# A change to a kernel

A Trainium2 kernel in raw Bass. Each change is traced through the code before it is run; then its result is given, and at the end why.

## The inputs

The reference program's inputs, by name, type and shape:

~~~text
x: float32 [4, 256, 256]
ctx_2048: float32 [4, 1601, 256]
mask_BxSx4224_bf0: bool [4, 256, 528]
L0_xattn_wq: float32 [256, 256]
L0_xattn_wk: float32 [256, 256]
L0_xattn_wv: float32 [256, 256]
L0_xattn_wo: float32 [256, 256]
L0_ffn_gate_w: float32 [32, 256]
L0_ffn_Wg: float32 [32, 256, 96]
L0_ffn_Wu: float32 [32, 256, 96]
L0_ffn_Wd: float32 [32, 96, 256]
L0_ffn_cWg: float32 [16, 256, 128]
L0_ffn_cWu: float32 [16, 256, 128]
L0_ffn_cWd: float32 [16, 128, 256]
L1_xattn_Wq: float32 [256, 2048]
L1_xattn_Wk: float32 [256, 512]
L1_xattn_Wv: float32 [256, 512]
L1_xattn_Wo: float32 [2048, 256]
L1_xattn_q_norm_w: float32 [128]
L1_xattn_k_norm_w: float32 [128]
L1_ffn_w_gate: float32 [1024, 256]
L1_ffn_w_up: float32 [1024, 256]
L1_ffn_w_down: float32 [256, 1024]
L1_ffn_ln_weight: float32 [1024]
~~~

## The kernel

This version passes the check below. Parts that the changes do not touch are left out, as marked.

~~~python
from contextlib import ExitStack
import concourse.bass as bass
from concourse import mybir
ALU = mybir.AluOpType
ACT = mybir.ActivationFunctionType
AX = mybir.AxisListType
F32 = mybir.dt.float32
F32R = mybir.dt.float32r
BF16 = mybir.dt.bfloat16
U32 = mybir.dt.uint32
P = 128
BANK = 512
HI, LO = 0, 1
PARTS = [(HI, HI), (HI, LO), (LO, HI)]
LN_EPS = 1e-5
class Signal:
    def __init__(self, sem, per_round, before=0):
        self.sem, self.per_round, self.before = sem, per_round, before
    def level(self, rnd, k):
        return rnd * self.per_round + (self.before + k)
# ... lines 21 to 29 left out
    def counted(self, name, per_round, before=0):
        return Signal(self.sem(name), per_round, before)
def f32(ap):
    return ap.bitcast(F32)
def cached_attention(nc, x_sb, eye, half_power, x, kv_cache, wq, wk, wv, wo):
    B, S, D = x.shape
# ... lines 36 to 47 left out
    with ExitStack() as ctx:
        r = Room(nc, ctx, "ca")
        sb, ps, sem, counted = r.sb, r.ps, r.sem, r.counted
# ... lines 51 to 95 left out
        w_in = sem("w_in")
# ... lines 97 to 119 left out
        def _(sp):
            sp.dma_start(x_sb[:, :, :], x.rearrange("b (t p) d -> p (b t) d", p=P)).then_inc(x_in, 16)
            for n, src in enumerate((wq, wk, wv, wo)):
                sp.dma_start(w_raw[:, n, :, :], src.rearrange("(c p) d -> p c d", p=P)).then_inc(w_in, 16)
            sp.wait_ge(cleared, 3)
            with sp.Fori(0, B) as b:
                sp.wait_ge(v_lo.sem, v_lo.level(b, 0))
                sp.wait_ge(exped.sem, exped.level(b, 0))
                row = kv_cache[bass.ds(b, 1), :, :]
                sp.dma_start(cache[:, 0:FULL, :],
                             row[:, 0:FULL * P, :].rearrange("b (t p) d -> p (b t) d", p=P)
                             ).then_inc(cache_in.sem, 16)
                sp.dma_start(cache[0:REST, FULL, :], row[:, FULL * P:KV, :].rearrange("b p d -> p (b d)")
                             ).then_inc(cache_in.sem, 16)
        @block.gpsimd
        def _(pool):
# ... lines 136 to 140 left out
            with pool.Fori(0, B) as b:
# ... lines 142 to 145 left out
                nc.gpsimd.tensor_tensor(v[:, LO, 0:KT, :], cache[:, :, :], f32(v[:, HI, 0:KT, :]),
                                        ALU.subtract).then_inc(v_lo.sem, 1)
        @block.scalar
        def _(act):
            for n in range(4):
                act.wait_ge(w_turned, n + 1)
                nc.scalar.activation(w[:, n, HI, :, :], ps_s[:, n, :].rearrange("p (c e) -> p c e", c=DC), ACT.Copy
# ... lines 153 to 156 left out
            with act.Fori(0, B) as b:
                def move_hi(m):
                    act.wait_ge(ready.sem, ready.level(b, m + 1))
                    src, dst = moves[m]
                    nc.scalar.activation(dst(HI), src, ACT.Copy).then_inc(hi.sem, 1)
                for m in range(M_CACHE):
                    move_hi(m)
                nc.scalar.activation(v[:, HI, 0:KT, :], cache[:, :, :], ACT.Copy).then_inc(v_hi.sem, 1)
# ... lines 165 to 174 left out
        def _(dve):
            dve.wait_ge(x_in, 16)
            for n in range(4):
                dve.wait_ge(w_hi, n + 1)
                nc.vector.tensor_tensor(w[:, n, LO, :, :], ps_s[:, n, :].rearrange("p (c e) -> p c e", c=DC), f32(w[:, n, HI, :, :]),
                                        ALU.subtract).then_inc(w_lo, 1)
            dve.sem_inc(lo.sem, 1)
            dve.sem_inc(added.sem, 1)
            with dve.Fori(0, B) as b:
                def move_lo(m):
                    dve.wait_ge(hi.sem, hi.level(b, m + 1))
                    src, dst = moves[m]
                    nc.vector.tensor_tensor(dst(LO), src, f32(dst(HI)), ALU.subtract).then_inc(lo.sem, 1)
# ... lines 188 to 198 left out
                for t in range(QT):
                    nc.vector.tensor_scalar(xn[:, t, :], x_sb[:, bass.ds(b * QT + t, 1), :]
                                            .rearrange("p a d -> p (a d)"), mean_var[:, t, 0:1],
                                            rstd[:, t:t + 1], ALU.subtract, ALU.mult).then_inc(xn_ready.sem, 1)
# ... lines 203 to 224 left out
        def _(pe):
            pe.wait_ge(w_in, 64)
# ... lines 227 to 233 left out
            with pe.Fori(0, B) as b:
                def free(m):
                    pe.wait_ge(lo.sem, lo.level(b, m + 1))
                def product(out, lhs, rhs, first, last):
                    for n, (a, c) in enumerate(PARTS):
                        mm = nc.tensor.matmul(out, lhs(a), rhs(c), start=first and n == 0, stop=last and n == 2)
# ... lines 240 to 314 left out
def experts(nc, x_sb, eye, half_power, gate_w, wg, wu, wd, cwg, cwu, cwd):
    TT, D = x_sb.shape[1], x_sb.shape[2]
    T = TT * P
    E = gate_w.shape[0]
    I = wg.shape[2]
# ... lines 320 to 330 left out
    with ExitStack() as ctx:
        r = Room(nc, ctx, "ex")
        sb, ps, sem, counted = r.sb, r.ps, r.sem, r.counted
# ... lines 334 to 403 left out
        def _(sp):
            sp.dma_start(gate[:, :], gate_w).then_inc(gate_in, 16)
            def load(i, u):
                n = width[u]
                gu = raw[u][:, 0:2 * DC * n].rearrange("p (m c i) -> p m c i", m=2, c=DC)
                for m, src in enumerate(((wg, wu), (wg, wu), (cwg, cwu))[u]):
                    e = 2 * i + u if u < 2 else i
                    sp.dma_start(gu[:, m, :, :], src[bass.ds(e, 1), :, :].rearrange("e (p c) i -> p (e c) i", p=P)
                                 ).then_inc(raw_in[u].sem, 16)
                src = (wd, wd, cwd)[u]
                sp.dma_start(raw[u][0:n, 2 * DC * n:2 * DC * n + D],
                             src[bass.ds(e, 1), :, :].rearrange("e i d -> (e i) d")).then_inc(raw_in[u].sem, 16)
            sp.wait_ge(cleared, 2)
            for u in range(U):
                load(0, u)
            def ahead(i):
                for u in range(U):
                    sp.wait_ge(w_lo[u].sem, w_lo[u].level(i, 0))
                    load(i, u)
            with sp.Fori(1, ROUNDS) as i:
                ahead(i)
        @block.gpsimd
        def _(pool):
# ... lines 427 to 432 left out
            def w_low(i, u):
                pool.wait_ge(w_hi[u].sem, w_hi[u].level(i, 1))
                nc.gpsimd.tensor_tensor(w[u][:, LO, :], raw[u][:, :], f32(w[u][:, HI, :]), ALU.subtract
# ... lines 436 to 438 left out
            def body(i, first, last):
                for u in range(U):
                    n = width[u]
                    for h in range(HALVES):
                        pool.wait_ge(a_hi.sem, a_hi.level(i, u * HALVES + h + 1))
                        nc.gpsimd.tensor_tensor(aT[u][0:n, LO, h * BANK:(h + 1) * BANK], act_gu[0:n, h, :],
                                                f32(aT[u][0:n, HI, h * BANK:(h + 1) * BANK]), ALU.subtract
                                                ).then_inc(a_lo.sem, 1)
                    slot, at = turn(i, u)
                    if not (last and u > 0):
# ... lines 449 to 451 left out
        def _(act):
            for m in range(HALVES * DC + 1):
                act.wait_ge(turned, m + 1)
                src, dst = turned_moves[m]
                nc.scalar.activation(dst(HI), src, ACT.Copy).then_inc(turned_hi, 1)
            act.wait_ge(above_ready, 1)
            nc.scalar.activation(top_exp[:, :, :], above[:, :, :], ACT.Exp).then_inc(exp_ready, 1)
            def w_high(i, u, waits):
# ... lines 460 to 462 left out
                nc.scalar.activation(w[u][:, HI, :], raw[u][:, :], ACT.Copy).then_inc(w_hi[u].sem, 1)
            w_high(0, 0, False)
            w_high(0, 1, False)
            def body(i, first, last):
                for u in range(U):
# ... lines 468 to 473 left out
                    for h in range(HALVES):
# ... lines 475 to 477 left out
                        nc.scalar.activation(aT[u][0:n, HI, h * BANK:(h + 1) * BANK], act_gu[0:n, h, :], ACT.Copy
                                             ).then_inc(a_hi.sem, 1)
                    slot, at = turn(i, u)
                    if not (last and u > 0):
# ... lines 482 to 484 left out
        def _(dve):
# ... lines 486 to 493 left out
            for t in range(TT):
                nc.vector.tensor_scalar(xn[:, t, :], x_sb[:, t, :], mean_var[:, t, 0:1], rstd[:, t:t + 1],
                                        ALU.subtract, ALU.mult).then_inc(xn_ready, 1)
            for m in range(HALVES * DC + 1):
                dve.wait_ge(turned_hi, m + 1)
                src, dst = turned_moves[m]
                nc.vector.tensor_tensor(dst(LO), src, f32(dst(HI)), ALU.subtract).then_inc(turned_lo, 1)
# ... lines 501 to 513 left out
            nc.vector.tensor_tensor(above[:, :, :], top[:, :, 0:TOP], top[:, :, 0:1].broadcast_to([P, TT, TOP]),
                                    ALU.subtract).then_inc(above_ready, 1)
# ... lines 516 to 540 left out
            def body(i, first, last):
# ... lines 542 to 560 left out
        def _(pe):
            def product(out, lhs, rhs, first, last):
                for n, (a, c) in enumerate(PARTS):
                    mm = nc.tensor.matmul(out, lhs(a), rhs(c), start=first and n == 0, stop=last and n == 2)
# ... lines 565 to 608 left out
            def body(i, first, last):
# ... lines 610 to 613 left out
                    elif not first:
                        down(i - 1, U - 1, False)
            rounds(pe, body)
            down(ROUNDS - 1, U - 1, False)
def grouped_attention(nc, x_sb, eye, half_power, encoder, wq, wk, wv, wo, q_norm_w, k_norm_w):
    TT, D = x_sb.shape[1], x_sb.shape[2]
    B, KV, _ = encoder.shape
    QT = TT // B
    S = QT * P
    DH = q_norm_w.shape[0]
    G = wk.shape[1] // DH
    HG = wq.shape[1] // (G * DH)
    DC = D // P
    FULL = KV // P
    REST = KV - FULL * P
    KT = FULL + 1
    COLS_EVEN = KV + KV % 2
    NB = -(-KV // BANK)
    RMS_EPS = 1e-6
    STEPS = HG * QT
    KVJ = (KT + 1) // 2
    ENCJ = 6 + DC
    TB = 3
    K_EARLY = 8
    WQ, WKV, WO = DC * HG * DH, DC * 2 * DH, HG * D
    assert DH == P and DC == 2 and QT == 2 and HG == 4 and G == 4 and NB == 4 and FULL == 12
    HALF = 2 * BANK
    key_tiles = [range(0, 4), range(4, 8), range(8, 12), range(12, 13)]
    JOBS = len(key_tiles)
    RING = ("xT", "encT", "q", "kv", "qT", "kT", "pT", "y")
    ROW = [("encT", m, G) for m in (0, 3, 1, 4, 2, 5, 6, 7)]
    def step_plan(n, last):
        g, s = n // STEPS, n % STEPS
        turn = [("pT", (n - 1) * JOBS + k, 0) for k in range(JOBS)] if 1 <= n <= STEPS * G else []
        more, to = [], g + 1
        if n < STEPS * G and not (last and g == G - 1):
            more = {0: [("q", 0, to), ("q", 1, to), ("q_eps", 0, to)],
                    1: [("q_scale", 0, to)],
                    2: [("kv", 0, to), ("kv", 1, to), ("kv", 2, to)],
                    3: [("qT", 0, to), ("qT", 1, to)],
                    4: [("kv", 3, to), ("k_eps", 0, to), ("kv", 4, to)],
                    5: [("k_scale", 0, to), ("kT", 0, to), ("kT", 1, to)],
                    6: [("kv", 5, to), ("kv", 6, to), ("k_eps", 1, to)],
                    7: [("k_scale", 1, to), ("kT", 2, to), ("kT", 3, to)]}[s]
        if s == 4 and 0 < g < G:
            more = [("y", g - 1, 0)] + more
        if not last:
            more = more + {(G - 2, 5): [("norm", 0, G)], (G - 2, 6): ROW[:2], (G - 2, 7): [("xT", 0, G)] + ROW[2:4],
                           (G - 1, 0): ROW[4:6], (G - 1, 1): ROW[6:]}.get((g, s), [])
        out = []
        while turn or more:
            if turn:
                out.append(turn.pop(0))
            if more:
                out.append(more.pop(0))
        return out
    PROLOGUE = ([("norm", 0, 0)] + [("encT", m, 0) for m in range(ENCJ)] + [("xT", 0, 0)]
                + [("q", 0, 0), ("q", 1, 0), ("q_eps", 0, 0)] + [("kv", j, 0) for j in range(4)]
                + [("k_eps", 0, 0), ("q_scale", 0, 0)] + [("kv", j, 0) for j in range(4, KVJ)]
                + [("k_eps", 1, 0), ("qT", 0, 0), ("qT", 1, 0), ("k_scale", 0, 0), ("kT", 0, 0), ("kT", 1, 0),
# ... lines 674 to 680 stand in the diff
    def places(entries):
        at, n, a = {}, 0, 0
        for e in entries:
            if e[0] in RING:
                a += e[0] != "y"
                at[e] = (n, a)
                n += 1
        return at, n, a
    pro_at, PRO, PRO_ACT = places(PROLOGUE)
    body_at, BODY, BODY_ACT = places([e for p in plans[False] for e in p])
    last_at, _, _ = places([e for p in plans[True] for e in p])
    assert BODY % TB == 0
    with ExitStack() as ctx:
        r = Room(nc, ctx, "ga")
        sb, ps, sem, counted = r.sb, r.ps, r.sem, r.counted
        w_in_raw = sb("w_in_raw", [P, WQ + WKV])
        w_in = sb("w_in", [P, 2, WQ + WKV], F32R)
        w_out_raw = sb("w_out_raw", [P, WO])
        w_out = sb("w_out", [P, 2, WO], F32R)
        norm_w = sb("norm_w", [P, 2])
        qk_w = sb("qk_w", [P, 1])
        fence = sb("fence", [P, 1])
        enc = sb("enc", [P, KT, D])
        encT = sb("encT", [P, 2, DC, COLS_EVEN], F32R)
        stats = sb("stats", [P, QT, 6])
        mean_var = sb("mean_var", [P, QT, 2])
        var_eps = sb("var_eps", [P, QT])
        rstd = sb("rstd", [P, QT])
        hT = sb("hT", [P, 2, DC, S], F32R)
        q_sq = sb("q_sq", [P, QT * HG])
        q_sq_eps = sb("q_sq_eps", [P, QT * HG])
        q_scale = sb("q_scale", [P, QT * HG])
        k_sq = sb("k_sq", [P, KT])
        k_sq_eps = sb("k_sq_eps", [P, KT])
        k_scale = sb("k_scale", [P, KT])
        qn = sb("qn", [P, QT, HG * DH])
        xn = qn[:, :, 0:D]
        kn = sb("kn", [P, KT, DH])
        qT = [sb(f"qT{i}", [P, 2, HG, S], F32R) for i in range(2)]
        kT = [sb(f"kT{i}", [P, 2, COLS_EVEN], F32R) for i in range(2)]
        v = [sb(f"v{i}", [P, 2, KT, DH], F32R) for i in range(2)]
        probs = [sb(f"probs{i}", [P, KV]) for i in range(2)]
        bank_max = sb("bank_max", [P, NB])
        neg_max = sb("neg_max", [P, 2])
        half_sum = sb("half_sum", [P, 2, 2])
        row_sum = sb("row_sum", [P, 1])
        inv_sum = sb("inv_sum", [P, 4])
        inv_rows = sb("inv_rows", [P, S])
        out_n = sb("out_n", [P, S])
        pT = sb("pT", [P, 2, KT, S], F32R)
        oT = sb("oT", [P, 2, HG, S], F32R)
        ps_s = ps("ps_s", [P, NB, BANK])
        ps_t = ps("ps_t", [P, TB, BANK])
        ps_m = ps("ps_m", [P, 2, S])
        cleared = sem("cleared")
        norm_in = sem("norm_in")
        qk_ready = sem("qk_ready")
# ... lines 738 to 745 stand in the diff
        stat = counted("stat", 4)
        var_ready = counted("var_ready", 1)
        rstd_ready = counted("rstd_ready", 1)
        xn_ready = counted("xn_ready", 1)
        q_eps = counted("q_eps", 1)
        q_scaled = counted("q_scaled", 1)
        q_normed = counted("q_normed", 1)
        k_eps = counted("k_eps", 2)
        k_scaled = counted("k_scaled", 2)
        k_normed = counted("k_normed", 2)
        full = counted("full", BODY, before=PRO)
        read = counted("read", BODY_ACT, before=PRO_ACT)
        empty = counted("empty", BODY, before=PRO)
        scores = counted("scores", N_STEPS * NB)
        maxed = counted("maxed", N_STEPS)
        neg_ready = counted("neg_ready", N_STEPS)
        exped = counted("exped", 2 * N_STEPS)
        summed = counted("summed", N_STEPS)
        inverted = counted("inverted", N_STEPS)
        UNITS = N_STEPS // QT
        out_ready = counted("out_ready", UNITS)
        inv_here = counted("inv_here", UNITS)
        out_here = counted("out_here", UNITS)
        out_hi = counted("out_hi", UNITS)
        out_lo = counted("out_lo", UNITS)
        block = ctx.enter_context(nc.Block())
        class Rows:
            def __init__(self, b, last):
                self.b, self.last, self.at = b, last, last_at if last else body_at
            def place(self, e):
                return self.at[e][0]
            def bank(self, e):
                return (self.at[e][0] + PRO) % TB
            def full(self, e):
                return full.sem, full.level(self.b, self.at[e][0] + 1)
            def read(self, e):
                return read.sem, read.level(self.b, self.at[e][1])
            def empty(self, e):
                return empty.sem, empty.level(self.b, self.at[e][0] + 1)
            def before(self, e):
                return empty.sem, empty.level(self.b, self.at[e][0] - TB + 1)
        class Start(Rows):
            def __init__(self):
                self.b, self.last, self.at = 0, False, pro_at
            def bank(self, e):
                return self.at[e][0] % TB
            def full(self, e):
                return full.sem, self.at[e][0] + 1
            def read(self, e):
                return read.sem, self.at[e][1]
            def empty(self, e):
                return empty.sem, self.at[e][0] + 1
            def before(self, e):
                return empty.sem, self.at[e][0] - TB + 1
        def rows(eng, body):
            with eng.Fori(0, B - 1) as b:
                body(b, False)
            body(B - 1, True)
        def enc_block(m):
            return [(4 * (m % 3) + k, m // 3) for k in range(4)] if m < 6 else [(FULL, m - 6)]
        def kv_tiles(j):
            tiles = range(2 * j, min(2 * j + 2, KT))
            return tiles, P if tiles[-1] < FULL else REST
        def ring_parts(e, bank, p):
            kind, m, _ = e
            src = ps_t[:, bank, :]
            if kind == "xT":
                return src.rearrange("p (c s) -> p c s", c=DC), lambda s: hT[:, s, :, :]
            if kind == "encT":
                if m < 6:
                    at = 4 * (m % 3) * P
                    return src, lambda s: encT[:, s, m // 3, at:at + 4 * P]
                return src[:, 0:REST], lambda s: encT[:, s, m - 6, FULL * P:KV]
            if kind == "qT":
                return (src.rearrange("p (h s) -> p h s", h=HG),
                        lambda s: qT[p][:, s, :, m * P:(m + 1) * P])
            if kind == "kT":
                a = key_tiles[m][0] * P
                n = P * len(key_tiles[m]) if m < JOBS - 1 else REST
                return src[:, 0:n], lambda s: kT[p][:, s, a:a + n]
            step, k = m // JOBS, m % JOBS
            t, a, n = step % QT, key_tiles[k][0], len(key_tiles[k])
            top = P if a < FULL else REST
            return (src[0:top, 0:n * P].rearrange("p (k s) -> p k s", k=n),
                    lambda s: pT[0:top, s, a:a + n, t * P:(t + 1) * P])
        @block.sync
        def _(sp):
            sp.dma_start(norm_w[:, 0:1], q_norm_w.rearrange("(p a) -> p a", a=1)).then_inc(norm_in, 16)
            sp.dma_start(norm_w[:, 1:2], k_norm_w.rearrange("(p a) -> p a", a=1)).then_inc(norm_in, 16)
            sp.wait_ge(cleared, 5)
            def load_encoder(b):
                row = encoder[bass.ds(b, 1), :, :]
                sp.dma_start(enc[:, 0:FULL, :], row[:, 0:FULL * P, :].rearrange("b (t p) d -> p (b t) d", p=P)
# ... lines 839 to 848 stand in the diff
                                 ).then_inc(w_in_in.sem, 16)
            def load_out(g):
                sp.dma_start(w_out_raw[:, :].rearrange("p (h d) -> p h d", h=HG),
# ... lines 852 to 861 stand in the diff
                    load_encoder(b + 1)
                for g in range(G):
# ... lines 864 to 870 stand in the diff
            rows(sp, body)
        @block.gpsimd
        def _(pool):
            nc.gpsimd.memset(kn[:, FULL, :], 0.0).then_inc(cleared, 1)
            nc.gpsimd.memset(k_sq[:, FULL:KT], 1.0).then_inc(cleared, 1)
# ... lines 876 to 884 stand in the diff
                if kind == "norm":
                    pool.wait_ge(var_ready.sem, var_ready.level(b, 1))
                    nc.gpsimd.tensor_tensor(rstd[:, :], var_eps[:, :], half_power[:, 0:QT], ALU.pow
                                            ).then_inc(rstd_ready.sem, 1)
                if kind == "q_eps":
                    pool.wait_ge(q_eps.sem, q_eps.level(n, 1))
                    nc.gpsimd.tensor_tensor(q_scale[:, :], q_sq_eps[:, :], half_power[:, 0:QT * HG], ALU.pow
                                            ).then_inc(q_scaled.sem, 1)
                if kind == "k_eps":
                    a, z = ((0, K_EARLY), (K_EARLY, KT))[m]
# ... lines 895 to 904 stand in the diff
                    for e in plans[last][n]:
                        small(e, b + 1, b * G + e[2])
                    if n >= 4 and n % 2 == 0:
                        u = (n - 4) // 2
# ... lines 909 to 926 stand in the diff
                    return
                act.wait_ge(*rows_.full(e))
                bank = rows_.bank(e)
                if kind == "q":
                    for h in range(HG):
                        last_one = nc.scalar.activation(qn[:, m, h * DH:(h + 1) * DH],
                                                        ps_t[:, bank, h * DH:(h + 1) * DH], ACT.Square,
                                                        accum_out=q_sq[:, m * HG + h:m * HG + h + 1])
                elif kind == "kv":
                    tiles, top = kv_tiles(m)
                    src = ps_t[0:top, bank, 0:len(tiles) * 2 * DH].rearrange("p (t m d) -> p t m d", m=2, d=DH)
                    for i, tile in enumerate(tiles):
                        nc.scalar.activation(kn[0:top, tile, :], src[:, i, 0, :], ACT.Square,
                                             accum_out=k_sq[0:top, tile:tile + 1])
                    last_one = nc.scalar.activation(v[p][0:top, HI, tiles[0]:tiles[-1] + 1, :], src[:, :, 1, :],
                                                    ACT.Copy)
                else:
                    src, dst = ring_parts(e, bank, p)
# ... lines 945 to 956 stand in the diff
                    if k == 0:
                        act.wait_ge(neg_ready.sem, neg_ready.level(b, n + 1))
                    a, z = ((0, HALF), (HALF, KV))[k]
                    nc.scalar.activation(probs[n % 2][:, a:z],
                                         ps_s[:, :, :].rearrange("p n m -> p (n m)")[:, a:z], ACT.Exp,
                                         bias=neg_max[:, n % 2:n % 2 + 1],
                                         accum_out=half_sum[:, n % 2, k:k + 1]).then_inc(exped.sem, 1)
                for n in range(N_STEPS + DRAIN):
                    g, s = n // STEPS, n % STEPS
                    plan = plans[last][n]
                    u = (n - 4) // 2
                    with_out = n >= 4 and n % 2 == 0
                    if with_out:
                        act.wait_ge(out_ready.sem, out_ready.level(b, u + 1))
                        nc.scalar.activation(inv_rows[:, :], ps_m[:, 1, :], ACT.Copy
                                             ).then_inc(inv_here.sem, 1)
                    jobs = [e for e in plan if e[0] in RING and e[0] != "y"]
                    a, z = EXP_AT
                    for e in jobs[:a]:
                        ring(row, e, e[2] % 2)
                    if n < N_STEPS:
                        exp(n, 0)
                    for e in jobs[a:z]:
                        ring(row, e, e[2] % 2)
                    if n < N_STEPS:
                        exp(n, 1)
                    for e in jobs[z:]:
                        ring(row, e, e[2] % 2)
                    if with_out:
                        act.wait_ge(out_here.sem, out_here.level(b, u + 1))
# ... lines 987 to 995 stand in the diff
                        nc.scalar.activation(w_out[:, HI, :], w_out_raw[:, :], ACT.Copy).then_inc(w_out_hi.sem, 1)
            rows(act, body)
        @block.vector
        def _(dve):
            dve.wait_ge(norm_in, 32)
            nc.vector.tensor_tensor(qk_w[:, :], norm_w[:, 0:1], norm_w[:, 1:2], ALU.mult).then_inc(qk_ready, 1)
            dve.wait_ge(cleared, 5)
            def norm(b):
                for t in range(QT):
                    nc.vector.bn_stats(stats[:, t, :], x_sb[:, bass.ds(b * QT + t, 1), :]
                                       .rearrange("p a d -> p (a d)")).then_inc(stat.sem, 1)
                dve.wait_ge(stat.sem, stat.level(b, QT))
                nc.vector.memset(fence[:, :], 0.0)
                for t in range(QT):
                    nc.vector.bn_aggr(mean_var[:, t, :], stats[:, t, :]).then_inc(stat.sem, 1)
                dve.wait_ge(stat.sem, stat.level(b, 2 * QT))
                nc.vector.tensor_scalar(var_eps[:, :], mean_var[:, :, 1], LN_EPS, None, ALU.add
                                        ).then_inc(var_ready.sem, 1)
                dve.wait_ge(rstd_ready.sem, rstd_ready.level(b, 1))
                for t in range(QT):
                    last_one = nc.vector.tensor_scalar(xn[:, t, :], x_sb[:, bass.ds(b * QT + t, 1), :]
                                                       .rearrange("p a d -> p (a d)"), mean_var[:, t, 0:1],
                                                       rstd[:, t:t + 1], ALU.subtract, ALU.mult)
                last_one.then_inc(xn_ready.sem, 1)
            def entry(rows_, e, b, b_next, n):
                kind, m, _ = e
                p = e[2] % 2
                if kind == "norm":
                    norm(b_next)
                elif kind == "q_eps":
                    nc.vector.tensor_scalar(q_sq_eps[:, :], q_sq[:, :], DH * RMS_EPS, None, ALU.add
                                            ).then_inc(q_eps.sem, 1)
                elif kind == "q_scale":
                    dve.wait_ge(q_scaled.sem, q_scaled.level(n, 1))
                    heads = qn[:, :, :].rearrange("p t (h d) -> p (t h) d", d=DH)
                    nc.vector.tensor_tensor(heads, heads, q_scale[:, :].unsqueeze(2)
                                            .broadcast_to([P, QT * HG, DH]), ALU.mult).then_inc(q_normed.sem, 1)
                elif kind == "k_eps":
                    a, z = ((0, K_EARLY), (K_EARLY, KT))[m]
                    nc.vector.tensor_scalar(k_sq_eps[:, a:z], k_sq[:, a:z], 1.0 / DH, RMS_EPS, ALU.mult, ALU.add
                                            ).then_inc(k_eps.sem, 1)
                elif kind == "k_scale":
                    a, z = ((0, K_EARLY), (K_EARLY, KT))[m]
                    dve.wait_ge(k_scaled.sem, k_scaled.level(n, m + 1))
                    nc.vector.tensor_tensor(kn[:, a:z, :], kn[:, a:z, :], k_scale[:, a:z].unsqueeze(2)
                                            .broadcast_to([P, z - a, DH]), ALU.mult).then_inc(k_normed.sem, 1)
                elif kind == "y":
                    dve.wait_ge(*rows_.full(e))
                    tokens = x_sb[:, bass.ds(b * QT, QT), :]
                    nc.vector.tensor_tensor(tokens, tokens, ps_t[:, rows_.bank(e), :]
                                            .rearrange("p (t d) -> p t d", t=QT), ALU.add).then_inc(empty.sem, 1)
                else:
                    dve.wait_ge(*rows_.read(e))
                    bank = rows_.bank(e)
                    if kind == "q":
                        ins = nc.vector.tensor_copy(qn[:, m, :], ps_t[:, bank, :])
                    elif kind == "kv":
                        tiles, top = kv_tiles(m)
                        src = ps_t[0:top, bank, 0:len(tiles) * 2 * DH].rearrange("p (t m d) -> p t m d", m=2, d=DH)
                        at = slice(tiles[0], tiles[-1] + 1)
                        nc.vector.tensor_copy(kn[0:top, at, :], src[:, :, 0, :])
                        ins = nc.vector.tensor_tensor(v[p][0:top, LO, at, :], src[:, :, 1, :],
                                                      f32(v[p][0:top, HI, at, :]), ALU.subtract)
                    elif kind == "kT":
                        src, dst = ring_parts(e, bank, p)
                        ins = nc.vector.scalar_tensor_tensor(dst(LO), src, qk_w[:, 0:1], f32(dst(HI)),
                                                             ALU.mult, ALU.subtract)
                    else:
                        src, dst = ring_parts(e, bank, p)
                        ins = nc.vector.tensor_tensor(dst(LO), src, f32(dst(HI)), ALU.subtract)
# ... lines 1066 to 1069 left out
            def body(b, last):
                row = Rows(b, last)
# ... lines 1072 to 1075 left out
                                                           ps_s[:, k, 0:min(BANK, KV - k * BANK)], AX.X, ALU.max)
                    last_one.then_inc(maxed.sem, 1)
                    dve.wait_ge(maxed.sem, maxed.level(b, n + 1))
                    nc.vector.tensor_reduce(neg_max[:, n % 2:n % 2 + 1], bank_max[:, :], AX.X, ALU.max,
                                            negate=True).then_inc(neg_ready.sem, 1)
                def invert(n):
                    dve.wait_ge(exped.sem, exped.level(b, 2 * n + 2))
                    nc.vector.tensor_tensor(row_sum[:, :], half_sum[:, n % 2, 0:1], half_sum[:, n % 2, 1:2],
                                            ALU.add).then_inc(summed.sem, 1)
                    dve.wait_ge(summed.sem, summed.level(b, n + 1))
                    nc.vector.reciprocal(inv_sum[:, n % 4:n % 4 + 1], row_sum[:, :]).then_inc(inverted.sem, 1)
                for n in range(N_STEPS + DRAIN):
                    if n < N_STEPS:
                        largest(n)
                    if 1 <= n <= N_STEPS:
                        invert(n - 1)
                    if n >= 4 and n % 2 == 0:
                        u = (n - 4) // 2
                        dve.wait_ge(inv_here.sem, inv_here.level(b, u + 1))
                        if u:
                            dve.wait_ge(out_lo.sem, out_lo.level(b, u))
                        nc.vector.tensor_tensor(out_n[:, :], ps_m[:, 0, :], inv_rows[:, :], ALU.mult
                                                ).then_inc(out_here.sem, 1)
                    for e in plans[last][n]:
                        entry(row, e, b, b + 1, b * G + e[2])
            rows(dve, body)
        @block.tensor
        def _(pe):
            def product(out, lhs, rhs, first, last):
                for n, (a, c) in enumerate(PARTS):
                    mm = nc.tensor.matmul(out, lhs(a), rhs(c), start=first and n == 0, stop=last and n == 2)
                return mm
            pe.wait_ge(cleared, 5)
            def ring(rows_, e, b_next, n):
                kind, m, _ = e
                if kind not in RING:
                    return
                bank = rows_.bank(e)
                out = ps_t[:, bank, :]
                if rows_.place(e) >= TB or rows_.at is not pro_at:
                    pe.wait_ge(*rows_.before(e))
                if kind == "xT":
                    pe.wait_ge(xn_ready.sem, xn_ready.level(b_next, 1))
                    for c in range(DC):
                        for t in range(QT):
                            mm = nc.tensor.transpose(out[:, (c * QT + t) * P:(c * QT + t + 1) * P],
                                                     xn[:, t, c * P:(c + 1) * P], eye[:, :])
                elif kind == "encT":
                    if m == 0:
                        pe.wait_ge(enc_in.sem, enc_in.level(b_next, 32))
                    for k, (tile, c) in enumerate(enc_block(m)):
                        top = P if tile < FULL else REST
                        at = k * P
                        mm = nc.tensor.transpose(out[:, at:at + top], enc[0:top, tile, c * P:(c + 1) * P],
                                                 eye[0:top, 0:top])
                elif kind == "q":
                    if m == 0:
                        pe.wait_ge(w_in_lo.sem, w_in_lo.level(n, 1))
                        if ("xT", 0, e[2]) in rows_.at:
                            pe.wait_ge(*rows_.empty(("xT", 0, e[2])))
                    for c in range(DC):
# ... lines 1137 to 1142 stand in the diff
                        top = P if tile < FULL else REST
                        for c in range(DC):
                            mm = product(out[0:top, i * 2 * DH:(i + 1) * 2 * DH],
                                         lambda s: encT[:, s, c, tile * P:tile * P + top],
                                         lambda s: w_in[:, s, WQ + c * 2 * DH:WQ + (c + 1) * 2 * DH],
                                         c == 0, c == DC - 1)
                elif kind == "qT":
                    pe.wait_ge(q_normed.sem, q_normed.level(n, 1))
                    for h in range(HG):
                        mm = nc.tensor.transpose(out[:, h * P:(h + 1) * P], qn[:, m, h * DH:(h + 1) * DH], eye[:, :])
                elif kind == "kT":
                    pe.wait_ge(k_normed.sem, k_normed.level(n, 1 if key_tiles[m][-1] < K_EARLY else 2))
                    for k, tile in enumerate(key_tiles[m]):
                        top = P if tile < FULL else REST
                        mm = nc.tensor.transpose(out[:, k * P:k * P + top], kn[0:top, tile, :], eye[0:top, 0:top])
                elif kind == "pT":
                    step, k = m // JOBS, m % JOBS
                    pe.wait_ge(exped.sem, exped.level(rows_.b, 2 * step + k // 2 + 1))
                    for i, tile in enumerate(key_tiles[k]):
                        top = P if tile < FULL else REST
                        mm = nc.tensor.transpose(out[0:top, i * P:(i + 1) * P],
                                                 probs[step % 2][:, tile * P:tile * P + top], eye[:, :])
                elif kind == "y":
                    pe.wait_ge(w_out_lo.sem, w_out_lo.level(rows_.b * G + m, 1))
                    pe.wait_ge(out_lo.sem, out_lo.level(rows_.b, (m + 1) * HG))
                    for t in range(QT):
                        for h in range(HG):
                            mm = product(out[:, t * D:(t + 1) * D], lambda s: oT[:, s, h, t * P:(t + 1) * P],
                                         lambda s: w_out[:, s, h * D:(h + 1) * D], h == 0, h == HG - 1)
                mm.then_inc(full.sem, 1)
            start = Start()
            for e in PROLOGUE:
                ring(start, e, 0, 0)
            def body(b, last):
                row = Rows(b, last)
                def score(n):
                    g, s = n // STEPS, n % STEPS
                    h, t, p = s // QT, s % QT, g % 2
                    for k in range(NB):
                        if s == 0 and k == 0:
                            pe.wait_ge(*(row.empty(("kT", JOBS - 1, g)) if g else (empty.sem, empty.level(b, 0))))
                        if n and k in (0, 2):
                            pe.wait_ge(exped.sem, exped.level(b, 2 * (n - 1) + k // 2 + 1))
                        a, z = k * BANK, min((k + 1) * BANK, COLS_EVEN)
                        mm = product(ps_s[:, k, 0:z - a], lambda s: qT[p][:, s, h, t * P:(t + 1) * P],
                                     lambda s: kT[p][:, s, a:z], True, True)
                        mm.then_inc(scores.sem, 1)
                def weigh(u, k):
                    if k == 0:
                        pe.wait_ge(*row.empty(("pT", (2 * u + 1) * JOBS + JOBS - 1, 0)))
                        if u:
                            pe.wait_ge(out_here.sem, out_here.level(b, u))
                    values = v[u // HG % 2]
                    for tile in key_tiles[k]:
                        top = P if tile < FULL else REST
                        product(ps_m[:, 0, :], lambda s: values[0:top, s, tile, :],
                                lambda s: pT[0:top, s, tile, :], tile == 0, tile == KT - 1)
                def spread(u):
                    pe.wait_ge(inverted.sem, inverted.level(b, 2 * u + 2))
                    for t in range(QT):
# ... lines 1203 to 1207 left out
                for n in range(N_STEPS + DRAIN):
# ... lines 1209 to 1215 left out
                    for e in plans[last][n]:
                        if with_values and e[0] == "pT":
                            weigh(u, e[1] % JOBS)
                        ring(row, e, b + 1, b * G + e[2])
# ... lines 1220 to 1222 left out
def bit_ffn(nc, x_sb, eye, half_power, w_gate, w_up, w_down, ln_weight):
    TT, D = x_sb.shape[1], x_sb.shape[2]
    I = w_gate.shape[0]
# ... lines 1226 to 1234 left out
    with ExitStack() as ctx:
        r = Room(nc, ctx, "bf")
        sb, ps, sem, counted = r.sb, r.ps, r.sem, r.counted
# ... lines 1238 to 1275 left out
        w_in = sem("w_in")
# ... lines 1277 to 1308 left out
        def _(sp):
            for n, src in enumerate((w_gate, w_up, w_down)):
                sp.dma_start(w_raw[:, n, :].rearrange("p (a d) -> p a d", d=src.shape[1]),
                             src.rearrange("(a p) d -> p a d", p=P)).then_inc(w_in, 16)
            sp.dma_start(ln_w[:, :], ln_weight.rearrange("(a i) -> a i", a=1).broadcast_to([P, I])
# ... lines 1314 to 1326 left out
        def _(act):
            act.wait_ge(x_rounded, 1)
            nc.scalar.activation(xq[:, :, :], xn[:, :, :], ACT.Copy, bias=-ROUND).then_inc(x_quantized, 1)
            for n in range(W):
                act.wait_ge(w_clipped, n + 1)
                nc.scalar.activation(w_sign[:, n, :], w_clip[:, n, :], ACT.Copy, bias=-ROUND).then_inc(w_signed, 1)
            with act.Fori(0, TT // TILES) as i:
                for k in range(TILES):
# ... lines 1335 to 1342 left out
                    nc.scalar.activation(hq[k][:, :], h[k][:, :], ACT.Copy, bias=-ROUND).then_inc(quantized.sem, 1)
                    act.wait_ge(turned.sem, turned.level(i, k + 1))
                    nc.scalar.activation(hqT[k][:, :, :].rearrange("p a b -> p (a b)"), ps_t[:, k, :], ACT.Copy
                                         ).then_inc(here.sem, 1)
        @block.vector
        def _(dve):
# ... lines 1349 to 1360 left out
            dve.wait_ge(w_in, 16 * W)
# ... lines 1362 to 1364 left out
            for t in range(TT):
                then(nc.vector.tensor_scalar(xn[:, t, :], x_sb[:, t, :], mean_var[:, t, 0:1], rstd[:, t:t + 1],
                                             ALU.subtract, ALU.mult))
# ... lines 1368 to 1475 left out
def build(nc, x, ctx_2048, wq, wk, wv, wo, gate_w, wg, wu, wd, cwg, cwu, cwd, wq1, wk1, wv1, wo1, qw, kw,
          w_gate, w_up, w_down, ln_weight, out):
    B, S, D = x.shape
    TT = B * S // P
    with ExitStack() as ctx:
# ... lines 1481 to 1498 left out
        with nc.Block() as block:
            @block.sync
            def _(sp):
                sp.dma_start(out.rearrange("b (t p) d -> p (b t) d", p=P), x_sb[:, :, :]).then_inc(stored, 16)
                sp.wait_ge(stored, 16)
# ... lines 1504 to 1522 left out
~~~

## The check

Each version is built for the chip and then run in the instruction-level simulator with its race detector on. The run must end, and the outputs must be finite and agree with the reference within bounds. A version can fail by a data race, a semaphore race, a deadlock, NaN or inf, wrong values, a read of memory that it has not written, or a refusal by the build. The simulator fills memory that was never written with NaN and refuses most reads of bytes that still belong to an earlier tile.

## Change 1, to the kernel above

~~~diff
--- before.py
+++ after.py
@@ -674,7 +674,9 @@
                    ("k_scale", 1, 0), ("kT", 2, 0), ("kT", 3, 0)])
     N_STEPS = STEPS * G
     DRAIN = 3
-    EXP_AT = (1, 2)
+    EXP_AT = (2, 3)
+    IN_PARTS = ((0, WQ), (WQ, WQ + WKV))
+    SPLIT_AT = (1, 7)
     plans = {last: [step_plan(n, last) for n in range(N_STEPS + DRAIN)] for last in (False, True)}
     for last in plans:
         plans[last][-1].append(("y", G - 1, 0))
@@ -738,8 +740,8 @@
         R = B * G
         w_in_in = counted("w_in_in", 48)
         w_out_in = counted("w_out_in", 16)
-        w_in_hi = counted("w_in_hi", 1)
-        w_in_lo = counted("w_in_lo", 1)
+        w_in_hi = counted("w_in_hi", 2)
+        w_in_lo = counted("w_in_lo", 2)
         w_out_hi = counted("w_out_hi", 1)
         w_out_lo = counted("w_out_lo", 1)
         enc_in = counted("enc_in", 32)
@@ -839,10 +841,11 @@
                              ).then_inc(enc_in.sem, 16)
                 sp.dma_start(enc[0:REST, FULL, :], row[:, FULL * P:KV, :].rearrange("b p d -> p (b d)")
                              ).then_inc(enc_in.sem, 16)
-            def load_in(g):
+            def load_q(g):
                 sp.dma_start(w_in_raw[:, 0:WQ].rearrange("p (c e) -> p c e", c=DC),
                              wq.rearrange("(c p) e -> p c e", p=P)[:, :, g * HG * DH:(g + 1) * HG * DH]
                              ).then_inc(w_in_in.sem, 16)
+            def load_kv(g):
                 kv = w_in_raw[:, WQ:WQ + WKV].rearrange("p (c m e) -> p c m e", c=DC, m=2)
                 for m, src in enumerate((wk, wv)):
                     sp.dma_start(kv[:, :, m, :], src.rearrange("(c p) e -> p c e", p=P)[:, :, g * DH:(g + 1) * DH]
@@ -852,10 +855,13 @@
                              wo[g * HG * DH:(g + 1) * HG * DH, :].rearrange("(h p) d -> p h d", p=P)
                              ).then_inc(w_out_in.sem, 16)
             load_encoder(0)
-            load_in(0)
+            load_q(0)
+            load_kv(0)
             load_out(0)
             sp.wait_ge(w_in_lo.sem, 1)
-            load_in(1)
+            load_q(1)
+            sp.wait_ge(w_in_lo.sem, 2)
+            load_kv(1)
             def body(b, last):
                 if not last:
                     sp.wait_ge(full.sem, full.level(b, 0))
@@ -864,7 +870,9 @@
                     n = b * G + g
                     if not (last and g >= G - 2):
                         sp.wait_ge(w_in_lo.sem, w_in_lo.level(n + 1, 1))
-                        load_in((g + 2) % G)
+                        load_q((g + 2) % G)
+                        sp.wait_ge(w_in_lo.sem, w_in_lo.level(n + 1, 2))
+                        load_kv((g + 2) % G)
                     if not (last and g == G - 1):
                         sp.wait_ge(w_out_lo.sem, w_out_lo.level(n, 1))
                         load_out((g + 1) % G)
@@ -876,9 +884,10 @@
             for i in range(2):
                 nc.gpsimd.memset(f32(kT[i][:, :, KV:COLS_EVEN]), 0.0).then_inc(cleared, 1)
             nc.gpsimd.memset(fence[:, :], 0.0).then_inc(cleared, 1)
-            def split_in(n):
-                pool.wait_ge(w_in_hi.sem, w_in_hi.level(n, 1))
-                nc.gpsimd.tensor_tensor(w_in[:, LO, :], w_in_raw[:, :], f32(w_in[:, HI, :]), ALU.subtract
+            def split_in(n, k):
+                pool.wait_ge(w_in_hi.sem, w_in_hi.level(n, k + 1))
+                a, z = IN_PARTS[k]
+                nc.gpsimd.tensor_tensor(w_in[:, LO, a:z], w_in_raw[:, a:z], f32(w_in[:, HI, a:z]), ALU.subtract
                                         ).then_inc(w_in_lo.sem, 1)
             def small(e, b, n):
                 kind, m, _ = e
@@ -895,10 +904,12 @@
                     pool.wait_ge(k_eps.sem, k_eps.level(n, m + 1))
                     nc.gpsimd.tensor_tensor(k_scale[:, a:z], k_sq_eps[:, a:z], half_power[:, 0:z - a], ALU.pow
                                             ).then_inc(k_scaled.sem, 1)
-            split_in(0)
+            split_in(0, 0)
+            split_in(0, 1)
             for e in PROLOGUE:
                 small(e, 0, 0)
-            split_in(1)
+            split_in(1, 0)
+            split_in(1, 1)
             def body(b, last):
                 for n in range(N_STEPS + DRAIN):
                     g, s = n // STEPS, n % STEPS
@@ -909,18 +920,19 @@
                         pool.wait_ge(out_hi.sem, out_hi.level(b, u + 1))
                         nc.gpsimd.tensor_tensor(oT[:, LO, u % HG, :], out_n[:, :], f32(oT[:, HI, u % HG, :]),
                                                 ALU.subtract).then_inc(out_lo.sem, 1)
-                    if s == 7 and g < G and not (last and g >= G - 2):
-                        split_in(b * G + g + 2)
-                    if s == 7 and g < G:
+                    if s in SPLIT_AT and g < G and not (last and g >= G - 2):
+                        split_in(b * G + g + 2, SPLIT_AT.index(s))
+                    if s == 5 and g < G:
                         pool.wait_ge(w_out_hi.sem, w_out_hi.level(b * G + g, 1))
                         nc.gpsimd.tensor_tensor(w_out[:, LO, :], w_out_raw[:, :], f32(w_out[:, HI, :]), ALU.subtract
                                                 ).then_inc(w_out_lo.sem, 1)
             rows(pool, body)
         @block.scalar
         def _(act):
-            def split_in(n):
-                act.wait_ge(w_in_in.sem, w_in_in.level(n, 48))
-                nc.scalar.activation(w_in[:, HI, :], w_in_raw[:, :], ACT.Copy).then_inc(w_in_hi.sem, 1)
+            def split_in(n, k):
+                act.wait_ge(w_in_in.sem, w_in_in.level(n, (16, 48)[k]))
+                a, z = IN_PARTS[k]
+                nc.scalar.activation(w_in[:, HI, a:z], w_in_raw[:, a:z], ACT.Copy).then_inc(w_in_hi.sem, 1)
             def ring(rows_, e, p):
                 kind, m, _ = e
                 if kind not in RING or kind == "y":
@@ -945,12 +957,14 @@
                     scale = qk_w[:, 0:1] if kind == "kT" else 1.0
                     last_one = nc.scalar.activation(dst(HI), src, ACT.Copy, scale=scale)
                 last_one.then_inc(read.sem, 1)
-            split_in(0)
+            split_in(0, 0)
+            split_in(0, 1)
             act.wait_ge(qk_ready, 1)
             start = Start()
             for e in PROLOGUE:
                 ring(start, e, 0)
-            split_in(1)
+            split_in(1, 0)
+            split_in(1, 1)
             def body(b, last):
                 row = Rows(b, last)
                 def exp(n, k):
@@ -987,9 +1001,9 @@
                         if g and u % HG == 0:
                             act.wait_ge(*row.full(("y", g - 1, 0)))
                         nc.scalar.activation(oT[:, HI, u % HG, :], out_n[:, :], ACT.Copy).then_inc(out_hi.sem, 1)
-                    if s == 7 and g < G and not (last and g >= G - 2):
-                        split_in(b * G + g + 2)
-                    if s == 7 and g < G:
+                    if s in SPLIT_AT and g < G and not (last and g >= G - 2):
+                        split_in(b * G + g + 2, SPLIT_AT.index(s))
+                    if s == 5 and g < G:
                         if g:
                             act.wait_ge(*row.full(("y", g - 1, 0)))
                         act.wait_ge(w_out_in.sem, w_out_in.level(b * G + g, 16))
@@ -1137,6 +1151,8 @@
                         mm = product(out, lambda s: hT[:, s, c, m * P:(m + 1) * P],
                                      lambda s: w_in[:, s, c * HG * DH:(c + 1) * HG * DH], c == 0, c == DC - 1)
                 elif kind == "kv":
+                    if m == 0:
+                        pe.wait_ge(w_in_lo.sem, w_in_lo.level(n, 2))
                     if m == 0 and ("encT", ENCJ - 1, e[2]) in rows_.at:
                         pe.wait_ge(*rows_.empty(("encT", ENCJ - 1, e[2])))
                     for i, tile in enumerate(kv_tiles(m)[0]):
~~~

### Trace

1. Hunks in order.
   - `EXP_AT` goes from (1, 2) to (2, 3). `IN_PARTS` (q columns, kv columns) and `SPLIT_AT = (1, 7)` are new.
   - `w_in_hi` and `w_in_lo` go from 1 to 2 per round. `w_in_in` stays at 48.
   - `load_in` becomes `load_q` (one DMA) and `load_kv` (two DMAs) on `w_in_raw`. All three increment `w_in_in`.
   - The sync prologue and body wait for part 1, load q, wait for part 2, load kv.
   - GpSimd `split_in(n, k)` works on column slices, at s 1 and 7. The `w_out` split moves from s 7 to s 5.
   - ScalarE gets the same split, waiting for `(16, 48)[k]`, with the same move of `w_out`.
   - TensorE gets a wait on `w_in_lo.level(n, 2)` at kv job 0.

2. Levels of `w_in_lo`. GpSimd increments in the order (0,0), (0,1), (1,0), (1,1), then (2,0) at g=0 s=1, (2,1) at g=0 s=7, and so on.
   - The values are 1, 2, 3, 4, 5, 6. `level(n, 1)` is 2n+1 and `level(n, 2)` is 2n+2, so the two match part by part.
   - "q" job 0 waits for 2n+1 and kv job 0 for 2n+2, each before the first read of its columns.
   - `w_in_hi` is counted alike on ScalarE. Its second wait, `level(n, k + 1)`, is met only by the second copy.

3. Does the early split at s=1 overwrite q weights still being read?
   - `step_plan` puts ("q", 0, g+1) and ("q", 1, g+1) in step s=0 of group g.
   - ScalarE runs `act.wait_ge(*rows_.full(e))` for both in that step, before `split_in(b*G+g+2, 0)` at s=1. The increment on `full` sits on the last matmul of the job.
   - The Trainium skill says that matmuls complete in program order, so those q reads are over.
   - GpSimd writes LO only after `w_in_hi`, so it inherits this order.
   - The kv part is written at s=7, after kv job 6 in s=6 was waited for in the same way. No overwrite arises, the last group of a batch included, since `to` is then G and n moves on with it.

4. Raw buffer reuse. `load_q` for round n+2 is issued after `w_in_lo.level(n+1, 1)`. The GpSimd subtract of round n+1 part 0 has then read the q columns, and ScalarE's copy came before it through `w_in_hi`. `load_kv` is guarded by `level(n+1, 2)`. Both overwrites are ordered.

5. Now the DMA side. The lines are `load_q(0)`, `load_kv(0)`, `load_out(0)` with no wait between the first two.
   - `load_q` issues one DMA with `.then_inc(w_in_in.sem, 16)`. `load_kv` issues two, for `wk` and `wv`, each with 16 on the same semaphore.
   - ScalarE runs `act.wait_ge(w_in_in.sem, w_in_in.level(n, (16, 48)[k]))`. For n=0, k=0 this is a wait for 16.
   - Question: does 16 mean that the q weights have landed? Three DMAs with 48 increments in total are in flight. Issue order on the sync queue would have to be completion order.
   - The Trainium skill on DMA says that completion is not FIFO per issuing engine. It also says that with two DMAs in flight on one semaphore, early engine completions of the later one can fill the count, and asks for one semaphore per in-flight slot.
   - So 16 can be reached by the `wk` DMA, or by a mixture, with q columns still missing. The kv DMAs each move a smaller piece than q: per partition 2·128 floats against 2·512, as DC=2, HG=4, DH=128. That makes the overtaking plausible, not merely formal.
   - The version before waited for 48, the sum of all three, which no subset can meet. The new wait for 16 loses that.

6. Do later rounds separate the two loads?
   - Round 1: `load_q(1)` follows `w_in_lo >= 1`, then `sp.wait_ge(w_in_lo.sem, 2)`, then `load_kv(1)`. The value 2 comes from `split_in(0, 1)`, which waits for the old kv data and not for `load_q(1)`. Nothing holds `load_kv(1)` until `load_q(1)` lands.
   - ScalarE's wait for 48+16 = 64 can therefore also be met by a kv DMA of round 1.
   - In the body at b=0, g=0, `level(1, 1)` = 3 and `level(1, 2)` = 4 both come from the GpSimd prologue, so q(2) and kv(2) can again be in flight together. The wait for 96+16 = 112 is ambiguous too.
   - At g=1 the wait for 6 comes from s=7 of g=0. It depends on the data of round 2 only, never on q(3). The last loads of the final batch have the same form.
   - The wait for 48 in part 1 stays sound: it needs all increments of the round, and the next round's q load waits for that round's `w_in_lo` part 0 only. Checked for leakage: `load_q(1)` is issued after `w_in_lo >= 1`, while ScalarE may still be at its wait for 48. The 16 of q(1) can then help reach 48 while a kv DMA of round 0 is missing. So this wait is not sound either; it too can be met by different increments. This corrects the first sentence of this bullet.

7. Deadlock check on the moved work.
   - `w_out` at s=5 waits on ScalarE for `full(("y", g-1, 0))`. y of g-1 stands in the plan of s=4, one step earlier, and the y job needs `w_out_lo` of round g-1, made at s=5 of the previous group.
   - On the sync engine at g=0, levels 3 and 4 are already there, q(2) and kv(2) are issued, then `w_out_lo` of round 0 comes at s=5. At g=1 the wait for 5 is met at s=1 of g=0, and the wait for 6 at s=7 of g=0. The split at g=1 s=1 needs q(3), issued before. No cycle appears.

8. `EXP_AT = (2, 3)`. `exp(n, 0)` now follows two ring jobs of step n. pT job 0 of that step waits for `exped` of step n-1. Those jobs need `empty` from VectorE, which reaches its entries after `largest(n)`, and that needs the scores of n. Where TensorE calls `score` is left out, so this is not closed further; the printed lines show no dependence of those jobs on `exp(n, ...)`. `probs[n % 2]` was last read by pT of step n-2 in plan n-1, all waited for by ScalarE.

9. Operands. The slices are plain column ranges of SBUF tensors, with two SBUF inputs on GpSimd and none in PSUM. `f32()` is applied to HI as before. No allocation is added.

10. Weighing. The split weights, the reuse and the order of engines hold. The fault is the shared `w_in_in`: waits for 16 and for 48 in a round can be met by different DMA increments. It is present at the first `split_in(0, 0)`, on every schedule, because no wait separates the loads there. The unordered read of `w_in_raw` is a consequence of that wait, so the race detector should report the semaphore before a plain data race. The forecast is a semaphore race on `w_in_in`, at ScalarE's wait for 16.

Verdict before the run: it fails with a semaphore race (chance of passing: 5 in 100).

### Result

The version failed with a semaphore race.

~~~text
SemaphoreRace: Activation (I-2522) waits for semaphore $161 ga_w_in_in >= 16, which can be met by SP (I-2152) (incremented it to 16) and also by SP (I-2154) (incremented it to 48): on hardware the wait may pass after either.
~~~

## Trying a fix

Steps 5 and 6 found it: the message's `ga_w_in_in >= 16` is ScalarE's part 0 wait in `split_in`, and SP's increments to 16 and 48 come from the concurrent loads of one round. Each part needs its own semaphore, which also mends step 6's wait for 48.

~~~diff
--- before.py
+++ after.py
@@ -739,5 +739,5 @@
         qk_ready = sem("qk_ready")
         R = B * G
-        w_in_in = counted("w_in_in", 48)
+        w_in_in = [counted("w_in_q", 16), counted("w_in_kv", 32)]
         w_out_in = counted("w_out_in", 16)
         w_in_hi = counted("w_in_hi", 2)
@@ -845,10 +845,10 @@
                 sp.dma_start(w_in_raw[:, 0:WQ].rearrange("p (c e) -> p c e", c=DC),
                              wq.rearrange("(c p) e -> p c e", p=P)[:, :, g * HG * DH:(g + 1) * HG * DH]
-                             ).then_inc(w_in_in.sem, 16)
+                             ).then_inc(w_in_in[0].sem, 16)
             def load_kv(g):
                 kv = w_in_raw[:, WQ:WQ + WKV].rearrange("p (c m e) -> p c m e", c=DC, m=2)
                 for m, src in enumerate((wk, wv)):
                     sp.dma_start(kv[:, :, m, :], src.rearrange("(c p) e -> p c e", p=P)[:, :, g * DH:(g + 1) * DH]
-                                 ).then_inc(w_in_in.sem, 16)
+                                 ).then_inc(w_in_in[1].sem, 16)
             def load_out(g):
                 sp.dma_start(w_out_raw[:, :].rearrange("p (h d) -> p h d", h=HG),
@@ -931,5 +931,5 @@
         def _(act):
             def split_in(n, k):
-                act.wait_ge(w_in_in.sem, w_in_in.level(n, (16, 48)[k]))
+                act.wait_ge(w_in_in[k].sem, w_in_in[k].level(n, (16, 32)[k]))
                 a, z = IN_PARTS[k]
                 nc.scalar.activation(w_in[:, HI, a:z], w_in_raw[:, a:z], ACT.Copy).then_inc(w_in_hi.sem, 1)
~~~

Each wait now counts every increment of its part's round: 16 for q, 32 for kv. The next load of a part follows `w_in_lo` for that part, hence ScalarE's wait, so no later increment can help. One semaphore is added. The remaining risk is a fault hidden by the first, in the moved `w_out` split or `EXP_AT` beside left-out TensorE lines; the recounted order shows no cycle, so a pass is expected. Chance of passing: 88 in 100.

The patched version passed the check.

The run confirms that the patch cures the fault in the simulator (not run on a chip): each wait counts its part's full sum, so the shared count is gone at 16 and 48 alike. The forecast held. "Each part needs its own semaphore" is too strong: waiting for 48 in both parts would also do, but part 0 would then wait for kv. The patch gives up no hunk; `EXP_AT` and the moved `w_out` split were not tested alone.

## Why change 1 failed

The deciding rule is the Trainium skill's on DMA: completion is not FIFO per issuing engine, and increments of two DMAs in flight on one semaphore can mix. Before the change one wait took the round's full sum, and the next `load_in` followed that round's `w_in_lo`, so nothing else could fill the count. With the change, the wait for 16 can pass on kv increments, and a chip could copy q columns that have not landed into `w_in` (not run).

The trace in hindsight. The forecast before the run was right, and step 5 decided it. Step 6 first writes "The wait for 48 in part 1 stays sound" and corrects this itself. The message reports only the wait for 16, so that second ambiguity was not shown by a run; in the patched version it cannot arise, as q and kv no longer share a semaphore. The later-round values 64 and 112 recount correctly. Step 8 stays open because the `score` calls are left out; the patched version keeps `EXP_AT` at (2, 3) and passes, so the check found no deadlock there. Its link from these jobs through `empty` to `largest(n)` does not hold: `before` asks for the `empty` of three ring places earlier, which for the first two ring jobs of a step belongs to earlier entries that VectorE handles before `largest(n)`. Step 7's finding of no cycle fits the patched version, which keeps the moved `w_out` split.

To carry over. When a change splits one wait over several DMAs into waits for parts, check that increments of other DMAs still in flight cannot complete a wait's count, since DMA issue order does not fix completion order. One way is a semaphore for each part with a wait for its full sum, where the next load of a part is issued only after that wait.
